# Attention row-maxima delivery: the DMAs that place the turned maxima into the stacked Q tile move from the ScalarE queue to the SP queue

A Trainium2 kernel in raw Bass, reviewed for correctness before it was run.

## The reference

~~~python
import numpy as np
import jax
import jax.numpy as jnp
def _softmax(x, axis=-1):
    return jax.nn.softmax(x, axis=axis)
def _gelu(x):
    return jax.nn.gelu(x, approximate=True)
def _silu(x):
    return jax.nn.silu(x)
def _sigmoid(x):
    return jax.nn.sigmoid(x)
def _layernorm(x, axis=-1, eps=1e-05):
    m = jnp.mean(x, axis=axis, keepdims=True)
    v = jnp.var(x, axis=axis, keepdims=True)
    return (x - m) / jnp.sqrt(v + eps)
def _scatter_add(tgt, idx, src, axis=0):
    return tgt.at[idx].add(src)
def _segment_sum(src, seg, n):
    return jax.ops.segment_sum(src, seg, n)
kernel_name = 'mk_seq_postln_d1_jaxref_r8_d602ba'
def setup_inputs(seed: int=0):
    np.random.seed(seed)
    _w = jnp.asarray
    def _L0_attn_setup():
        import jax, jax.numpy as jnp
        import numpy as np
        DIM = 128
        N_HEADS = 16
        B, T = (2, 256)
        key = jax.random.key(seed)
        ks = jax.random.split(key, 9)
        s = 1.0 / np.sqrt(DIM)
        return {'x': jax.random.normal(ks[0], (B, T, DIM), dtype=jnp.float32), 'Wq': jax.random.normal(ks[1], (DIM, DIM), dtype=jnp.float32) * s, 'bq': jnp.zeros((DIM,), dtype=jnp.float32), 'Wk': jax.random.normal(ks[2], (DIM, DIM), dtype=jnp.float32) * s, 'bk': jnp.zeros((DIM,), dtype=jnp.float32), 'Wv': jax.random.normal(ks[3], (DIM, DIM), dtype=jnp.float32) * s, 'bv': jnp.zeros((DIM,), dtype=jnp.float32), 'Wo': jax.random.normal(ks[4], (DIM, DIM), dtype=jnp.float32) * s, 'bo': jnp.zeros((DIM,), dtype=jnp.float32)}
    _L0_attn_in = _L0_attn_setup()
    def _L0_ffn_setup():
        import jax, jax.numpy as jnp
        import numpy as np
        B, S, D, E, F = (2, 128, 128, 14, 256)
        key = jax.random.key(seed)
        k0, k1, k2, k3 = jax.random.split(key, 4)
        h = jax.random.normal(k0, (B, S, D), jnp.float32)
        gate_w = jax.random.normal(k1, (E, D), jnp.float32) * 0.02
        w1 = jax.random.normal(k2, (E, D, F), jnp.float32) * (1.0 / np.sqrt(D).astype(np.float32))
        b1 = jnp.zeros((E, F), jnp.float32)
        w2 = jax.random.normal(k3, (E, F, D), jnp.float32) * (1.0 / np.sqrt(F).astype(np.float32))
        b2 = jnp.zeros((E, D), jnp.float32)
        return {'h': h, 'gate_w': gate_w, 'w1': w1, 'b1': b1, 'w2': w2, 'b2': b2}
    _L0_ffn_in = _L0_ffn_setup()
    _d = {'L0_attn_x': _L0_attn_in['x'], 'L0_attn_Wq': _L0_attn_in['Wq'], 'L0_attn_bq': _L0_attn_in['bq'], 'L0_attn_Wk': _L0_attn_in['Wk'], 'L0_attn_bk': _L0_attn_in['bk'], 'L0_attn_Wv': _L0_attn_in['Wv'], 'L0_attn_bv': _L0_attn_in['bv'], 'L0_attn_Wo': _L0_attn_in['Wo'], 'L0_attn_bo': _L0_attn_in['bo'], 'L0_ffn_gate_w': _L0_ffn_in['gate_w'], 'L0_ffn_w1': _L0_ffn_in['w1'], 'L0_ffn_b1': _L0_ffn_in['b1'], 'L0_ffn_w2': _L0_ffn_in['w2'], 'L0_ffn_b2': _L0_ffn_in['b2']}
    _x0 = _d['L0_attn_x']
    _d['L0_attn_x'] = jax.random.normal(jax.random.fold_in(jax.random.key(seed), 1), (8, 512, 128), dtype=_x0.dtype)
    del _x0
    return _d
def reference(L0_attn_x, L0_attn_Wq, L0_attn_bq, L0_attn_Wk, L0_attn_bk, L0_attn_Wv, L0_attn_bv, L0_attn_Wo, L0_attn_bo, L0_ffn_gate_w, L0_ffn_w1, L0_ffn_b1, L0_ffn_w2, L0_ffn_b2):
    def _L0_attn_ref(x, Wq, bq, Wk, bk, Wv, bv, Wo, bo):
        import jax, jax.numpy as jnp
        import numpy as np
        DIM = 128
        N_HEADS = 16
        B, T = (2, 256)
        Bv, Tv, d = x.shape
        n = N_HEADS
        hd = d // n
        Q = x @ Wq.T + bq
        K = x @ Wk.T + bk
        V = x @ Wv.T + bv
        Q = Q.reshape(Bv, Tv, n, hd).transpose(0, 2, 1, 3)
        K = K.reshape(Bv, Tv, n, hd).transpose(0, 2, 1, 3)
        V = V.reshape(Bv, Tv, n, hd).transpose(0, 2, 1, 3)
        scale = 1.0 / jnp.sqrt(jnp.asarray(d, dtype=x.dtype))
        scores = jnp.einsum('bnqd,bnkd->bnqk', Q, K) * scale
        causal = jnp.tril(jnp.ones((Tv, Tv), dtype=bool))
        scores = jnp.where(causal, scores, jnp.asarray(-jnp.inf, dtype=scores.dtype))
        attn = jax.nn.softmax(scores, axis=-1)
        out = jnp.einsum('bnqk,bnkd->bnqd', attn, V)
        out = out.transpose(0, 2, 1, 3).reshape(Bv, Tv, d)
        return out @ Wo.T + bo
    def _L0_ffn_ref(h, gate_w, w1, b1, w2, b2):
        import jax, jax.numpy as jnp
        import numpy as np
        B, S, D, E, F = (2, 128, 128, 14, 256)
        Bb, Ss, Dd = h.shape
        x = h.reshape(Bb * Ss, Dd)
        logits = x @ gate_w.T
        probs = jax.nn.softmax(logits, axis=-1)
        top2_p, top2_i = jax.lax.top_k(probs, 2)
        w = top2_p / jnp.maximum(top2_p.sum(-1, keepdims=True), 1e-10)
        hh = jnp.einsum('nd,edf->nef', x, w1) + b1
        hh = jax.nn.gelu(hh, approximate=False)
        all_out = jnp.einsum('nef,efd->ned', hh, w2) + b2
        n = jnp.arange(x.shape[0])
        out0 = all_out[n, top2_i[:, 0]]
        out1 = all_out[n, top2_i[:, 1]]
        moe_out = w[:, 0:1] * out0 + w[:, 1:2] * out1
        result = jnp.clip(x + moe_out, -100.0, 100.0).reshape(Bb, Ss, Dd)
        return result
    x = L0_attn_x
    x = _layernorm(x + _L0_attn_ref(x, L0_attn_Wq, L0_attn_bq, L0_attn_Wk, L0_attn_bk, L0_attn_Wv, L0_attn_bv, L0_attn_Wo, L0_attn_bo), axis=-1)
    x = _layernorm(x + _L0_ffn_ref(x, L0_ffn_gate_w, L0_ffn_w1, L0_ffn_b1, L0_ffn_w2, L0_ffn_b2), axis=-1)
    return x
_drawn_inputs = setup_inputs
def setup_inputs(seed=0):
    import zlib
    import numpy as np
    out = dict(_drawn_inputs(seed))
    spreads = {'L0_attn_bq': (0.0, 0.63),
     'L0_attn_bk': (0.0, 0.8),
     'L0_attn_bv': (0.0, 0.1),
     'L0_attn_bo': (0.0, 0.1),
     'L0_ffn_b1': (0.0, 0.348),
     'L0_ffn_b2': (0.0, 0.1)}
    factors = {}
    for name, (base, spread) in spreads.items():
        noise = np.random.default_rng([zlib.crc32(name.encode()), seed]).standard_normal(out[name].shape)
        drawn = base * np.exp(spread * noise) if base else spread * noise
        out[name] = jnp.asarray(drawn.astype(out[name].dtype))
    for name, factor in factors.items():
        out[name] = (out[name] * factor).astype(out[name].dtype)
    return out
~~~

## The kernel before

This version passed the check below.

Parts that the change does not touch are left out, as marked.

~~~python
from contextlib import ExitStack
import concourse.bass as bass
from concourse import mybir
ALU = mybir.AluOpType
ACT = mybir.ActivationFunctionType
AX = mybir.AxisListType
F32 = mybir.dt.float32
F32R = mybir.dt.float32r
BF16 = mybir.dt.bfloat16
I32 = mybir.dt.int32
def post_ln_attention_moe(nc, x, xT, WqT, bq, WkT, bk, WvT, bv, WoT, bo, gateT, w1, b1T, w2, b2, out):
    B, T, D = x.shape
    P = 128
    H = 16
    HD = D // H
    NQ = T // P
    NG = H // 4
    E, _, F = w1.shape
    FC = F // P
    NTOK = B * T
    TILES = NTOK // P
    TOPK = 2
    REG = NTOK + P
    ROW = D + 4
    DUMP = E * REG
    STEP = 16
    HLAG, YLAG = 2, 4
    RING = 4
    LOOK = 4
    WR = 8
    ADD_LAG = 4
    B1_AT, W2_AT, B2_AT, WCOLS = F, F + FC, 2 * F + FC, 2 * F + FC + D
    FIN = 4
    NT = NTOK * TOPK // P + E - 1
    KNOWN = B - 2
    FULL = 32
    assert FULL <= (KNOWN * T * TOPK - E * (P - 1)) // P
    SCALE = 1.0 / float(D) ** 0.5
    EPS = 1e-5
    NEG = -1e30
    NBANK = 10
    NUNIT = 5
    EB = NQ * E
    with ExitStack() as ctx:
        def sb(name, shape, dt=F32):
            return ctx.enter_context(nc.sbuf_tensor(name, shape, dt))
        def sem(name):
            return ctx.enter_context(nc.semaphore(name))
        dq = nc.dram_tensor("dq", [H, HD, 8, T], BF16).ap()
        dk = nc.dram_tensor("dk", [2, H, HD, 8, T], BF16).ap()
        xs_dram = nc.dram_tensor("xs_dram", [DUMP + P, ROW], F32).ap()
        o_dram = nc.dram_tensor("o_dram", [TOPK * NTOK, D], F32).ap()
# ... lines 53 to 59 left out
        DG = D + E
# ... lines 61 to 73 left out
        filler = sb("filler", [P, 2, 2 * T], BF16)
        qst = sb("qst", [P, NG, 2, T], BF16)
        kst = sb("kst", [P, NG, 2, 2, T], BF16)
        vst = sb("vst", [P, NQ, H, 48])
        nmax = sb("nmax", [P, NG, 16])
        nmq = sb("nmq", [P, 2, 32], BF16)
        nmrows = sb("nmrows", [P, 2, 32], BF16)
        probs = sb("probs", [P, 2, 2, 5 * T])
        TB = T // 32
# ... lines 83 to 125 left out
        tile_ei = [sb(n, [2, P], I32) for n in ("tiles_first", "tiles_rest")]
        pad = sb("pad", [P, ROW])
        gw = sb("gw", [P, 6, TILES])
        xs = sb("xs", [P, STEP, ROW])
        xsT = sb("xsT", [P, RING, P])
        w_cur = sb("w_cur", [P, WR // 2, WCOLS])
        hT_sb = sb("hT_sb", [P, RING, F])
        PICK = 8
        PICKS = ((0, 1, 2), (0, 2), (0, 4), (0,))
        PICK_OF = {("q", 1): (0, 0), ("q", 2): (1, 3), ("q", 3): (3, 4), ("k", 1): (0, 2), ("k", 2): (2, 1), ("k", 3): (3, 0)}
        picks = probs[:].rearrange("p u h t -> p (u h t)").bitcast(BF16)[:, 0:len(PICKS) * (PICK + 2 * P)].rearrange(
            "p (n x) -> p n x", n=len(PICKS))
        k_ones = sb("k_ones", [P, 1])
        y_sb = probs[:, 0, 0, 0:STEP * D].rearrange("p (n d) -> p n d", d=D)
        diag = probs[:].rearrange("p u h t -> p (u h t)")[:, STEP * D:(STEP + B * TOPK * NQ) * D].rearrange(
            "p (q k i w) -> p q k i w", q=B, k=TOPK, i=NQ)
        fin_o = experts[:].rearrange("p e f -> p (e f)")[:, 0:B * NQ * TOPK * D].rearrange(
            "p (u i k d) -> p u i k d", u=B, i=NQ, k=TOPK)
        fin = qst[:].rearrange("p c e t -> p (c e t)").bitcast(F32).rearrange("p (u t) -> p u t", u=FIN)
        fin_st = sb("fin_st", [P, 2, NQ, 6])
        fin_mv = sb("fin_mv", [P, 4, NQ, 2])
        fin_rs = sb("fin_rs", [P, 4, NQ])
        fin_off = sb("fin_off", [P, 4, NQ])
        psum = ctx.enter_context(nc.psum_tensor("psum", [P, 8, T], F32))
        ps_s = psum[:, 0:4, :].rearrange("p (s k) t -> p s k t", s=2)
        ps_t = psum[:, 4:6, :]
        ps_o = psum[:, 6, :]
        ps_m = psum[:, 7, :]
        S = {n: sem(n) for n in """
            wk_loaded wq_loaded bk_loaded bq_loaded weights_loaded experts_loaded bias_placed tab_T
            picks_ready picked stacked_act stacked_dve
            idents_ready masks_ready iota_ready const_ready scratch_src scratch_set
            st_zeroed xT_loaded xTv_loaded x_loaded xbo_ready
            q_parts k_parts q_left k_left q_stored k_stored m_high m_split m_turned
            m_rows st_filled exp_done s_filled s_reduced masked
            pv_first pv_filled rz_ready o_ready
            gate_loaded wo_loaded bias_means gate_centred w_turned w_turned_out wo_gated gate_folded bv_widened bo_folded lg_copied lg_link
            stats_ready aggr_ready vpe_ready rstd_ready moff_link moff_ready x1_ready x1_ids x1b_ready xr_copied
            top_link hot_ready rank_link pos_ready slot_ready
            gate_exp first_link tab_link free_known tables_ready padded gate_link
            xsT_filled xsT_copied w_copied h_filled gelu_done y_filled y_copied
            diag_ready summed clipped residual_pool residual_dve fin_stats fin_aggr fin_terms fin_rstd fin_off
            fin_ready
            """.split()}
        ITEMS = ("ot", "q", "k", "va", "vb", "on", "woa", "wob", "rk")
        filled = {n: sem(n + "_filled") for n in ITEMS if n not in ("ot", "on")}
        drained = {n: sem(n + "_drained") for n in ITEMS if n not in ("q", "k")}
        xs_loaded = [sem(f"xs_loaded_{r}") for r in range(STEP)]
        scattered = [sem(f"scattered_{parity}") for parity in ("even", "odd")]
        y_scattered = [sem(f"y_scattered_{r}") for r in range(STEP)]
        o_loaded = [sem(f"o_loaded_{q}") for q in range(B)]
        o_loaded_rest = sem("o_loaded_rest")
        out_stored = sem("out_stored")
        qk_loaded = [sem(f"qk_loaded_{c}") for c in range(NG)]
        MISC = {
            (0, 2): "q", (0, 9): "va",
            (1, 1): "vb", (1, 3): "woa", (1, 5): "wob",
            (3, 2): "k", (3, 9): "rk"}
        PART_STEP = 2
        UNIT_AT = {1: 0, 3: 1, 5: 2, 7: 3, 9: 4}
        STRIP = 32
        TWO = 2 * STRIP
        UNIT_PARTS = ([(7, 0)], [(6, 0), (0, 7 * TWO)], [(5, 0), (1, 6 * TWO)], [(4, 0), (2, 5 * TWO)], [(3, 0)])
        M_AT = 3
        PV_AT = {6: (0,), 9: (1, 3, 2)}
        PV_MASKS = {0: 4, 1: 4, 3: 5, 2: 6}
        PV_EXPS = {0: 7, 1: 9, 3: 9, 2: 10}
        OT_AT = 0
        FOLD_AT = {0: 0, 3: 1, 6: 2}
        SHARED_AT = {(1, 4): "woa", (1, 6): "wob", (3, 9): "rk"}
        STATS_AT = {(1, 5): (0, 1), (1, 7): (2, 3)}
        AGGR_AT = (1, 8)
        LOGITS_AT = (2, 2)
        LN_AT = {(2, 6): (0, 1), (2, 8): (2, 3)}
        TOP_AT = {(2, 4): (0,), (2, 6): (1,), (2, 8): (2,), (3, 1): (3,), (3, 2): (4,), (3, 4): (5,), (3, 6): (6,)}
        RANK_AT = {(0, 1): (0,), (0, 3): (1,), (0, 5): (2,)}
        NTOP = 13
        LAST = {
            "misc": {**{at: item for at, item in MISC.items() if item != "rk"}, (2, 8): "rk"},
            "shared": {**{at: item for at, item in SHARED_AT.items() if item != "rk"}, (2, 9): "rk"},
            "top": {(2, 2): (0, 1, 2, 3, 4, 5), (2, 6): (6,)},
            "rank": {(2, 9): (0, 1, 2)},
            "ln": {(2, 4): (0, 1), (2, 6): (2, 3)},
            "copy": (2, 8),
            "scatter": {(0, 1): (0, 1), (1, 0): (2, 3, 4), (1, 1): (5, 6, 7)},
            "early": {(2, 1): range(TOPK * NQ)}}
        TABLE_AT = ((2, 6), (3, 0), (3, 7), (3, 8))
        BIAS_AT = (0, 3)
        IDS_AT = (0, 4)
        OFFSET_AT = (2, 1)
        SCATTER_AT = {(0, 1): (0, 1), (1, 0): (2,), (1, 1): (3,), (2, 0): (4, 5), (2, 1): (6, 7)}
        def live(b):
            return 0 <= b < B
        def closing(b):
            return b == B - 1
        def last_group(b, c):
            return closing(b) and c == NG - 1
        def misc_of(b):
            return LAST["misc"] if closing(b) else MISC
        def ahead(b, c, n):
            return b + (c + n) // NG, (c + n) % NG
        def owner(b, c, item):
            if item == "m":
                bb, cc = ahead(b, c, 1)
                return bb, cc, bb * NG + cc
            bb = b + {"q": 1, "k": 2, "va": 0, "vb": 0}.get(item, -1)
            return bb, None, bb
        ORDER = sorted(MISC)
        def before(b, c, k):
            n = ORDER.index((3, 9) if misc_of(b)[c, k] == "rk" else (c, k))
            bb = b
            for _ in range(3 * len(ORDER)):
                n -= 1
                if n < 0:
                    n, bb = len(ORDER) - 1, bb - 1
                item = MISC[ORDER[n]]
                ob, _, count = owner(bb, ORDER[n][0], item)
                if live(ob):
                    return item, count + 1
            return None
        def batches(body):
            for b in range(-1, B + 1):
                body(b, b % 2)
        def lookup(engine, row, top, j):
            at = j if j < FULL else j - FULL
            _, found = nc.values_load_multi_w_load_instructions(
                tile_ei[j >= FULL][row:row + 1, at:at + LOOK], engines=(engine,), min_val=0, max_val=top,
# ... lines 253 to 266 left out
        TAIL = {
# ... lines 268 to 272 left out
        DVE_AHEAD = 4
        SPREADS = ((0, 1), (2, 3), (4, 5), (6,), (7,))
        POOL_ADDS = {0: 0, 2: 0, 4: 1}
        TAIL_STEPS = {"pe": 12, "act": 12, "dve": 13}
        TABLE_STEP = 13
        TAKE_STEP = 16
        OUT_AHEAD = 4
        OUT_FIRST = 9
        FIRST_STEPS = 16
        TAB_STEPS = 13
        DIAG_FROM = 14
        def tile_live(j, count=NT):
            return 0 <= j < count
        def seg(g, j):
            h = g % 2
            at = {0: h * T, 1: 2 * T + h * T, 3: 2 * T + h * T + 3 * P, 2: 4 * T + h * 2 * P}[j]
            return at, T - P * j
        def pad_rows(eng, engine, first, end):
            eng.wait_ge(S["free_known"], 1)
            _, rows = nc.values_load_multi_w_load_instructions(
                first_free[0:1, first:end], engines=(engine,), min_val=0, max_val=DUMP,
                skip_runtime_bounds_check_because="a region holds every token and a tile more")
            for row in rows:
                eng.dma_start(xs_dram[bass.ds(row, P), :], pad[:]).then_inc(S["padded"], 16)
        block = ctx.enter_context(nc.Block())
        @block.sync
        def _(sp):
            sp.dma_start(xT_sb[:], xT[0]).then_inc(S["xT_loaded"], 16)
            sp.dma_start(wq_sb[:], WqT).then_inc(S["wq_loaded"], 16)
            sp.dma_start(bq_sb[:], bq).then_inc(S["bq_loaded"], 16)
            sp.wait_ge(S["scratch_src"], 5)
            for fill, dst in ((0, dq), (1, dk[0]), (1, dk[1])):
                sp.dma_start(dst[:, :, 6:8].rearrange("h d r t -> (h d) (r t)"), filler[:, fill, :]
                             ).then_inc(S["scratch_set"], 16)
            def load_weights():
                sp.dma_start(xTv_sb[:], xT[0]).then_inc(S["xTv_loaded"], 16)
                sp.dma_start(wv_sb[:, 0:D], WvT).then_inc(S["weights_loaded"], 16)
            def load_wo():
                for g in range(4):
                    for dst, src in ((wo_sb[32 * g:32 * g + 32, 0:D], WoT), (bv_sb[32 * g:32 * g + 32, :], bv)):
                        sp.dma_start(dst, src.rearrange("(c g d) n -> g c (d n)", c=NG, g=4)[g]
                                     ).then_inc(S["wo_loaded"], 16)
                sp.dma_start(bo_bc[:], bo.to_broadcast([P, D])).then_inc(S["wo_loaded"], 16)
            def load_biases():
                sp.dma_start(b1_sb[:], b1T).then_inc(S["experts_loaded"], 16)
                sp.dma_start(experts[:, :, B2_AT:WCOLS],
                             b2.to_broadcast([P, E * D]).rearrange("p (e d) -> p e d", e=E)
                             ).then_inc(S["experts_loaded"], 16)
            def load_experts(part):
                if part == 0:
                    sp.dma_start(experts[:, :, 0:F], w1.rearrange("e d f -> d e f")).then_inc(S["experts_loaded"], 16)
                else:
                    ch = part - 1
                    sp.dma_start(experts[:, :, W2_AT + P * ch:W2_AT + P * ch + D],
                                 w2.rearrange("e (c p) d -> c p e d", c=FC)[ch]).then_inc(S["experts_loaded"], 16)
            def load_stacks(b, c, odd):
                if b == 0 and c == 0:
                    return
                if not (b == 0):
                    sp.wait_ge(S["st_filled"], (b - 1) * NBANK * NG + (c + 1) * NBANK)
                sp.wait_ge(S["k_stored"], (b + 1) * 48)
                for h in range(2):
                    sp.dma_start(kst[64 * h:64 * h + 64, c, h, :, :],
                                 dk[odd].rearrange("(c e h) d r t -> c h (d r) e t", h=2, e=2)[c, h]
                                 ).then_inc(qk_loaded[c], 16)
                sp.wait_ge(S["q_stored"], (b + 1) * 48)
                sp.dma_start(qst[:, c, :, :], dq.rearrange("(c e h) d r t -> c (h d r) e t", h=2, e=2)[c]
                             ).then_inc(qk_loaded[c], 16)
            def store_part(b, name, n, odd):
                d = (dq if name == "q" else dk[odd]).rearrange("h d r t -> (h d) r t")
                if name == "q":
                    rows = {1: d[:, 0:3], 2: d[:, 3:6:2], 3: d[:, 4:5]}[n]
                else:
                    rows = {1: d[:, 2:5], 2: d[:, 1:6:4], 3: d[:, 0:1]}[n]
                sp.wait_ge(S[name + "_parts"], 3 * b + n)
                first = 4 * HD if b == 0 else 0
                sp.dma_start(rows[first:P], part[f"{name}_{n}"][first:P, :].unsqueeze(1).to_broadcast(
                    [P - first, rows.shape[1], T])).then_inc(S[name + "_stored"], 16)
            def store_parts(b, name, odd):
                if name == "q" or not (b == 1):
                    for cc in range(NG):
                        taken = b if name == "q" else b - 1
                        if cc == 0:
                            taken = taken - 1
                        if not (taken == 0):
                            sp.wait_ge(qk_loaded[cc], taken * 48)
                for n in (1, 2, 3):
                    store_part(b, name, n, odd)
            def load_tiles(first, end):
                for j in range(first, end):
                    if (j - first) % LOOK == 0:
                        found = lookup(mybir.EngineType.SP, 1, DUMP, j)
                    if j >= STEP:
                        sp.wait_ge(y_scattered[j % STEP], 16 * (j // STEP))
                    sp.dma_start(xs[:, j % STEP, :], xs_dram[bass.ds(found[(j - first) % LOOK], P), :]
                                 ).then_inc(xs_loaded[j % STEP], 16)
            def body(b, odd):
                for c in range(NG):
                    nb, ncg = ahead(b, c, 3)
                    if live(nb):
                        if nb == 0 and ncg == 1:
                            sp.wait_ge(S["scratch_set"], 16 * 3)
                        load_stacks(nb, ncg, odd if c == 0 else 1 - odd)
                    if (b, c) == (-1, 2):
                        load_weights()
                    if (b, c) == (0, 0):
                        load_wo()
                    if (b, c) == (0, 2):
                        load_biases()
                    if b == 1 and c < 1 + FC:
                        load_experts(c)
                    if c == 0 and live(b + 1):
                        if not (b == -1):
                            store_parts(b + 1, "q", 1 - odd)
                        if live(b + 2):
                            sp.wait_ge(filled["q"], b + 2)
                            sp.dma_start(xT_sb[:], xT[bass.ds(b + 2, 1)].rearrange("b d t -> (b d) t")
                                         ).then_inc(S["xT_loaded"], 16)
                    if c == 3 and live(b + 2):
                        store_parts(b + 2, "k", odd)
                    if c == 1 and live(b) and live(b + 1):
                        sp.wait_ge(filled["vb"], b + 1)
                        sp.dma_start(xTv_sb[:], xT[bass.ds(b + 1, 1)].rearrange("b d t -> (b d) t")
                                     ).then_inc(S["xTv_loaded"], 16)
                    if c == 2 and live(b):
                        if not (b == 0):
                            sp.wait_ge(S["xbo_ready"], b)
                        sp.dma_start(xb[:], x[bass.ds(b, 1)].rearrange("b (i p) d -> p (b i) d", p=P)
                                     ).then_inc(S["x_loaded"], 16)
                    if c == 0 and b == B:
                        sp.wait_ge(S["tables_ready"], 1)
                        for parity in range(2):
                            sp.wait_ge(scattered[parity], KNOWN // 2 * NQ * TOPK * 16)
                        load_tiles(0, STEP)
                    if c == 2 and live(b - 1):
                        sp.wait_ge(S["x1_ready"], b * NQ)
                        sp.dma_start(xr[:, bass.ds((b - 1) * T, T)].rearrange("p (i d) -> p i d", i=NQ),
                                     x1s[1 - odd][0][:, :, 0:D]).then_inc(S["xr_copied"], 16)
            for n in (1, 2, 3):
                store_part(0, "k", n, 0)
                store_part(0, "q", n, 0)
            batches(body)
            load_tiles(STEP, STEP + OUT_FIRST)
            pad_rows(sp, mybir.EngineType.SP, 0, E // 2)
            pad_rows(sp, mybir.EngineType.SP, E // 2, E)
            sp.dma_start(xs_dram[DUMP:DUMP + P, :], pad[:]).then_inc(S["padded"], 16)
            load_tiles(STEP + OUT_FIRST, FULL)
            sp.wait_ge(S["padded"], 16 * (E + 1))
            for parity in range(2):
                sp.wait_ge(scattered[parity], B // 2 * NQ * TOPK * 16)
            sp.wait_ge(S["tables_ready"], 2)
            load_tiles(FULL, NT)
            for n in range(STEP):
                sp.wait_ge(y_scattered[n], 16 * -(-(NT - n) // STEP))
            def load_results(q, rows, loaded):
                per = TOPK * len(rows)
                sp.dma_start(fin_o[:, q, rows[0]:rows[-1] + 1, :, :].rearrange("p i k d -> p (i k) d"),
                             o_dram[q * T * TOPK:(q + 1) * T * TOPK, :].rearrange("(p r) d -> p r d", p=P)
                             [:, TOPK * rows[0]:TOPK * rows[0] + per, :]).then_inc(loaded, 16)
            def store_results(q, rows):
                sp.dma_start(out[q].rearrange("(i p) d -> p i d", p=P)[:, rows[0]:rows[-1] + 1, :],
                             xr[:, q * T:(q + 1) * T].rearrange("p (i d) -> p i d", i=NQ)[:, rows[0]:rows[-1] + 1, :]
                             ).then_inc(out_stored, 16)
            load_results(0, (0, 1), o_loaded[0])
            load_results(0, (2, 3), o_loaded_rest)
            for q in range(1, B):
                if q >= 2:
# ... lines 440 to 586 left out
            def spread(n):
                these = SPREADS[n]
                at, count = these[0] % 4, len(these)
                pool.wait_ge(S["fin_aggr"], NQ * (these[-1] + 1))
                if these[0] >= 4:
                    pool.wait_ge(S["fin_ready"], 2 * (these[-1] - 3))
                rs, off, mv_of = (t[:, at:at + count] for t in (fin_rs, fin_off, fin_mv))
                pool.tensor_scalar(rs, mv_of[:, :, :, 1], EPS, None, ALU.add).then_inc(S["fin_terms"], 1)
                pool.tensor_scalar(off, mv_of[:, :, :, 0], -1.0, None, ALU.mult).then_inc(S["fin_terms"], 1)
                pool.wait_ge(S["fin_terms"], 2 * n + 2)
                pool.tensor_tensor(rs, rs, mhalf[:].unsqueeze(1).to_broadcast([P, count, NQ]), ALU.pow
                                   ).then_inc(S["fin_rstd"], 1)
                pool.wait_ge(S["fin_rstd"], n + 1)
                pool.tensor_tensor(off, off, rs, ALU.mult).then_inc(S["fin_off"], 1)
            for n in range(len(SPREADS)):
                for q, ahead_of in POOL_ADDS.items():
                    if ahead_of == n:
                        add_rows(q)
                spread(n)
        @block.scalar
        def _(act):
            def exp_bank(b, c, k):
                n = (b * NG + c) * NBANK + k
                act.wait_ge(S["st_filled"], n + 1)
                if k == 0 and not (b * NG + c < 2):
                    act.wait_ge(S["pv_first"], b * NG + c - 1)
                if k == 2 and not (b * NG + c < 2):
                    act.wait_ge(S["pv_filled"], b * NG + c - 1)
                p, kk = k // 5, k % 5
                act.activation(probs[:, c % 2, p, kk * T:(kk + 1) * T], ps_t[:, k % 2, :], ACT.Exp,
                               scale=SCALE).then_inc(S["exp_done"], 1)
            def take_part(b, name, n, bank):
                if n == 1:
                    act.wait_ge(filled[name], b + 1)
                    if b == 0:
                        act.wait_ge(S["bq_loaded" if name == "q" else "bk_loaded"], 16)
                    else:
                        act.wait_ge(S[name + "_stored"], b * 48)
                else:
                    act.wait_ge(S[name + "_left"], 2 * b + n - 1)
                act.activation(part[f"{name}_{n}"][:], bank, ACT.Identity,
                               bias=(bq_sb if name == "q" else bk_sb)[:, 0:1]).then_inc(S[name + "_parts"], 1)
            def keep_values(b, item, odd):
                first = 0 if item == "va" else 2
                halves = ps_m[:, 0:2 * DG].rearrange("p (i w) -> p i w", i=2)
                act.wait_ge(filled[item], b + 1)
                if b == 0:
                    act.wait_ge(S["const_ready"], 4)
                act.activation(vst[:, first:first + 2, :, 16:16 + HD],
                               halves[:, :, 0:D].rearrange("p i (h d) -> p i h d", d=HD), ACT.Copy)
                act.activation(x_lg[:, odd, first:first + 2, :], halves[:, :, D:DG], ACT.Copy
                               ).then_inc(drained[item], 1)
            def layernorm_rows(b, rows, odd):
                if not (b < 2):
                    act.wait_ge(scattered[odd], (b - odd) * (NQ * TOPK * 8))
                    act.wait_ge(S["xr_copied"], 16 * (b - 1))
                act.wait_ge(S["moff_ready"], b + 1)
                for i in rows:
                    act.activation(x1s[odd][0][:, i, 0:D], y[:, i, :], ACT.Identity, bias=moff[:, i:i + 1],
                                   scale=rstd[:, i:i + 1]).then_inc(S["x1_ready"], 1)
            def body(b, odd):
                for c in range(NG):
                    for k in range(NBANK):
                        if k == M_AT and live(owner(b, c, "m")[0]):
                            _, oc, n = owner(b, c, "m")
                            act.wait_ge(S["m_turned"], n + 1)
                            for part_of in range(2):
                                act.dma_start(qst[6 + part_of:P:64, oc, :, :].rearrange("h e (s r) -> h e s r", r=STRIP),
                                              nmrows[part_of:P:2, oc % 2, :]).then_inc(S["m_rows"], 16)
                        item = MISC.get((c, k - 1) if k else (c - 1, NBANK - 1))
                        if item in ("va", "vb") and live(owner(b, c, item)[0]):
                            keep_values(owner(b, c, item)[0], item, odd)
                        if live(b):
                            exp_bank(b, c, k)
                        ln_at = LAST["ln"] if closing(b) else LN_AT
                        if (c, k) in ln_at and live(b - 1):
                            layernorm_rows(b - 1, ln_at[c, k], 1 - odd)
                        if (c, k) == (LAST["copy"] if closing(b) else (3, 1)) and live(b - 1):
                            act.wait_ge(S["x1_ready"], NQ * b)
                            act.activation(x1s[1 - odd][1][:, :, 0:D], x1s[1 - odd][0][:, :, 0:D], ACT.Copy
                                           ).then_inc(S["x1b_ready"], 1)
                        if b == B and (c, k) == (0, 0):
                            act.wait_ge(S["iota_ready"], 7)
                            act.activation(hT_sb[:, 1, 0:1], tile_no[:], ACT.Gelu)
                        if b == B:
                            for j in TAIL["act"].get((c, k), ()):
                                step(j)
                        for name in ("q", "k"):
                            for n in (1, 2, 3):
                                if MISC.get((c, k - 1 - PART_STEP * (n - 1))) == name:
                                    ob = owner(b, c, name)[0]
                                    if live(ob) and not (ob == 0):
                                        take_part(ob, name, n, ps_m)
            act.dma_start(wk_sb[:], WkT).then_inc(S["wk_loaded"], 16)
            act.dma_start(bk_sb[:], bk).then_inc(S["bk_loaded"], 16)
            act.dma_start(gate_sb[:], gateT).then_inc(S["gate_loaded"], 16)
            act.wait_ge(S["scratch_src"], 4)
            act.activation(hT_sb[:, 0, 0:1], filler[:, 0, 0:1], ACT.Identity)
            for n in (1, 2, 3):
                take_part(0, "k", n, ps_t[:, 0, :])
                take_part(0, "q", n, ps_m)
            act.wait_ge(S["picks_ready"], 2 + sum(len(rows) for rows in PICKS) + 4)
            for e in range(2):
                act.wait_ge(S["picked"], 1 + e)
                act.activation(kst[0:64, 0, 0, e, :], psum[0:64, 5 + e, :], ACT.Identity, bias=k_ones[0:64, 0:1]
                               ).then_inc(S["stacked_act"], 1)
            act.wait_ge(S["picked"], 4)
            act.activation(qst[:, 0, 1, :], ps_t[:, 0, :], ACT.Copy).then_inc(S["stacked_act"], 1)
            def step(j):
                if tile_live(j):
                    act.wait_ge(S["xsT_filled"], j + 1)
                    if j >= RING:
                        act.wait_ge(S["h_filled"], j - RING + 1)
                    act.activation(xsT[:, j % RING, :], psum[:, j % 2, 0:P], ACT.Copy).then_inc(S["xsT_copied"], 1)
                j = late("act", j, 0)
                if tile_live(j):
                    act.wait_ge(S["h_filled"], j + 1)
                    if j >= RING:
                        act.wait_ge(S["y_filled"], j - RING + 1)
                    for ch in range(FC):
                        last = act.activation(hT_sb[:, j % RING, P * ch:P * ch + P], psum[:, 2 + j % 2, P * ch:P * ch + P],
                                              ACT.Gelu, bias=expert(j)[:, B1_AT + ch:B1_AT + ch + 1])
                    last.then_inc(S["gelu_done"], 1)
            batches(body)
            act.wait_ge(S["top_link"], NTOP * B)
            act.activation(lgm[:], lgm[:], ACT.Exp).then_inc(S["gate_exp"], 1)
            act.activation(dm[:], dm[:], ACT.Exp).then_inc(S["gate_exp"], 1)
            def diagonal(n):
                q, k, i = n // (TOPK * NQ), n // NQ % TOPK, n % NQ
                act.activation(diag[:, q, k, i, :], ident[:], ACT.Copy,
                               scale=gw[:, 4 + k, q * NQ + i:q * NQ + i + 1]).then_inc(S["diag_ready"], 1)
            for j in range(TAIL_STEPS["act"], NT + HLAG):
# ... lines 719 to 732 left out
        def _(pe):
# ... lines 734 to 742 left out
            def score_unit(b, c, u):
# ... lines 744 to 754 left out
                for x in range(2):
                    bank = ps_s[:, (c + u) % 2, x, :]
                    for t, at in UNIT_PARTS[u]:
                        first, w = TWO * t + STRIP * x, TWO * (t + 1)
                        for g in range(4):
                            h, e = g // 2, g % 2
                            pe.matmul(bank[32 * g:32 * g + 32, at:at + w], qst[:, c, e, first:first + STRIP],
                                      kst[:, c, h, e, 0:w], start=(at == 0), stop=False, skip_group_check=True)
                    masked = TWO - STRIP * x
                    t, at = UNIT_PARTS[u][-1]
                    end = at + TWO * (t + 1)
# ... lines 766 to 771 left out
                    for g in range(4):
                        last = pe.matmul(diag_blocks[32 * g:32 * g + 32], bident[:, 0:STRIP],
                                         bmask[:, 0:len(UNIT_PARTS[u]), 0:masked], start=False, stop=True,
                                         skip_group_check=True)
                    last.then_inc(S["s_filled"], 1)
            def score_bank(b, c, k):
                n = (b * NG + c) * NBANK + k
                if k == 0:
                    pe.wait_ge(S["m_rows"], 32 * (b * NG + c + 1))
                if not (n < 2):
                    pe.wait_ge(S["exp_done"], n - 1)
                pair, kk = k // 5, k % 5
                for g in (2 * pair, 2 * pair + 1):
                    for j in range(NQ):
                        at, w = seg(g, j)
                        if at // T == kk:
                            last = columns(ps_t[:, k % 2, at % T:at % T + w],
                                           kst[:, c, g % 2, pair, P * j:P * j + P],
                                           qst[:, c, pair, P * j:T], start=True, stop=True)
                            if last_group(b, c):
                                last = columns(ps_t[:, k % 2, at % T:at % T + P], bmask[:, 0, :], bident[:],
# ... lines 793 to 827 left out
            def shared(b, c, k, item, odd):
                ob, oc, n = owner(b, c, item)
                if not live(ob) or (item in ("q", "k") and ob == 0):
                    return
# ... lines 832 to 867 left out
            def body(b, odd):
                for c in range(NG):
# ... lines 870 to 878 left out
                    for k in range(NBANK):
# ... lines 880 to 894 left out
                        for name in ("q", "k"):
                            for n in (1, 2):
                                if MISC.get((c, k - PART_STEP * n)) == name:
                                    ob = owner(b, c, name)[0]
                                    if live(ob) and not (ob == 0):
                                        take_off(ob, name, n, ps_m)
# ... lines 901 to 1023 left out
        def _(dve):
# ... lines 1025 to 1056 left out
            dve.wait_ge(S["picked"], 3)
            dve.tensor_copy(qst[:, 0, 0, :], psum[:, 2, :]).then_inc(S["stacked_dve"], 1)
            dve.wait_ge(S["picked"], 2)
            dve.tensor_scalar(kst[64:P, 0, 1, 1, :], psum[64:P, 6, :], k_ones[64:P, 0:1], None, ALU.add
# ... lines 1061 to 1104 left out
            def split_maxima(b, c):
# ... lines 1106 to 1113 left out
                if not (n < 2):
                    dve.wait_ge(S["m_rows"], 32 * (n - 1))
                dve.transpose(nmrows[:, c % 2, :], nmq[:, c % 2, :]).then_inc(S["m_turned"], 1)
            def last_ids():
                b, odd = B - 1, (B - 1) % 2
# ... lines 1119 to 1143 left out
            def shared(b, c, item, odd):
                ob, oc, n = owner(b, c, item)
                if not live(ob):
                    return
# ... lines 1148 to 1412 left out
_NAMES = ['x', 'xT', 'WqT', 'bq', 'WkT', 'bk', 'WvT', 'bv', 'WoT', 'bo', 'gateT', 'w1', 'b1T', 'w2', 'b2']
def kernel(**inputs):
# ... lines 1415 to 1431 left out
    for name in _NAMES:
        v = _np.ascontiguousarray(laid[name])
        arrays[f"in_{name}"] = v
        args.append(nc.dram_tensor(f"in_{name}", v.shape, _mybir.dt.from_np(v.dtype), kind="ExternalInput").ap())
    out = nc.dram_tensor("out", laid['x'].shape, F32, kind="ExternalOutput").ap()
# ... lines 1437 to 1440 left out
~~~

## The change

The two small DMAs per head group that copy the turned row maxima from `nmrows` into rows 6 and 7 of `qst` used to be issued by ScalarE at a fixed bank step, in the middle of its exponentials. They are now issued by SP in a helper, `send_maxima`, once per group, just after the stack load for three groups ahead. ScalarE no longer stalls on `m_turned` or spends issue time on DMAs, and the semaphore counts stay the same.

~~~diff
--- before.py
+++ after.py
@@ -185,9 +185,8 @@
         UNIT_AT = {1: 0, 3: 1, 5: 2, 7: 3, 9: 4}
         STRIP = 32
         TWO = 2 * STRIP
         UNIT_PARTS = ([(7, 0)], [(6, 0), (0, 7 * TWO)], [(5, 0), (1, 6 * TWO)], [(4, 0), (2, 5 * TWO)], [(3, 0)])
-        M_AT = 3
         PV_AT = {6: (0,), 9: (1, 3, 2)}
         PV_MASKS = {0: 4, 1: 4, 3: 5, 2: 6}
         PV_EXPS = {0: 7, 1: 9, 3: 9, 2: 10}
         OT_AT = 0
@@ -337,8 +336,14 @@
                                  ).then_inc(qk_loaded[c], 16)
                 sp.wait_ge(S["q_stored"], (b + 1) * 48)
                 sp.dma_start(qst[:, c, :, :], dq.rearrange("(c e h) d r t -> c (h d r) e t", h=2, e=2)[c]
                              ).then_inc(qk_loaded[c], 16)
+            def send_maxima(b, c):
+                _, oc, n = owner(b, c, "m")
+                sp.wait_ge(S["m_turned"], n + 1)
+                for part_of in range(2):
+                    sp.dma_start(qst[6 + part_of:P:64, oc, :, :].rearrange("h e (s r) -> h e s r", r=STRIP),
+                                 nmrows[part_of:P:2, oc % 2, :]).then_inc(S["m_rows"], 16)
             def store_part(b, name, n, odd):
                 d = (dq if name == "q" else dk[odd]).rearrange("h d r t -> (h d) r t")
                 if name == "q":
                     rows = {1: d[:, 0:3], 2: d[:, 3:6:2], 3: d[:, 4:5]}[n]
@@ -372,8 +377,10 @@
                     if live(nb):
                         if nb == 0 and ncg == 1:
                             sp.wait_ge(S["scratch_set"], 16 * 3)
                         load_stacks(nb, ncg, odd if c == 0 else 1 - odd)
+                    if live(owner(b, c, "m")[0]):
+                        send_maxima(b, c)
                     if (b, c) == (-1, 2):
                         load_weights()
                     if (b, c) == (0, 0):
                         load_wo()
@@ -646,14 +653,8 @@
                                    scale=rstd[:, i:i + 1]).then_inc(S["x1_ready"], 1)
             def body(b, odd):
                 for c in range(NG):
                     for k in range(NBANK):
-                        if k == M_AT and live(owner(b, c, "m")[0]):
-                            _, oc, n = owner(b, c, "m")
-                            act.wait_ge(S["m_turned"], n + 1)
-                            for part_of in range(2):
-                                act.dma_start(qst[6 + part_of:P:64, oc, :, :].rearrange("h e (s r) -> h e s r", r=STRIP),
-                                              nmrows[part_of:P:2, oc % 2, :]).then_inc(S["m_rows"], 16)
                         item = MISC.get((c, k - 1) if k else (c - 1, NBANK - 1))
                         if item in ("va", "vb") and live(owner(b, c, item)[0]):
                             keep_values(owner(b, c, item)[0], item, odd)
                         if live(b):
~~~

## The check

The check is the build for the chip, then a run in the instruction-level simulator with its race detector on. The run must end, and the outputs must be finite and agree with the reference within bounds. The ways it can end:

A. it passes
B. a data race: two accesses to the same memory (SBUF, PSUM or DRAM) that nothing orders, a PSUM bank conflict among them
C. a semaphore race: a wait that different increments can meet, or an increment or clear that is not ordered with a wait and can change what the wait sees
D. deadlock or hang: instructions wait on each other for ever, whether the build finds the cycle, the simulator stops, or the run times out
E. NaN or inf turns up in an output or on the way
F. wrong values: finite, but they differ from the reference by more than the check allows
G. a read of memory that was never written or still holds another tile's data, or an access out of bounds
H. the build refuses the kernel: no space, an operand or instruction that the hardware rules do not allow, or a check of the builder such as low-precision accumulation
I. the chip stops the program with an error

## The review, before the run

Number groups i = 4b+c. SP trip i now runs `load_stacks` for group i+3, then `send_maxima` for group i+1, then its other work.

**Deadlock.**
- The new wait is `sp.wait_ge(S["m_turned"], n + 1)` with n = i+1. The units of group i+1 appear to run in trip i-1, because the last unit is at k=9 and the old send was at k=3. Their stacks were loaded in SP trip i-2, so the wait needs nothing that SP does later.
- In the other direction, PE in trip i+1 waits for `m_rows` 32·(i+2), sent in SP trip i.
- Before that send, SP trip i-1 may wait for `q_parts` or `k_parts` (ACT k=7), `x1_ready` (ACT k=8), `xbo_ready` or `filled["vb"]`. Trip i then waits for `st_filled` 10·i. All but `xbo_ready` visibly come from trip i-1 or earlier.
- The stack load for group i+3 already had nearly this deadline, since PE uses it at k=1 of trip i+1.
- First trips: (-1,2) sends nothing, so `load_weights` is not held. (-1,3) sends group 0 before `store_parts(1, "k")`.
- At (0,0), `load_wo` now follows `m_turned` ≥ 2. A cycle would need DVE to wait on Wo, directly or through PE, before turning group 1. That code is hidden, but Wo is first used in trip (0,2), after group 1 is turned.
- Last trips: (B-1,2) sends the final group. (B-1,3) owns batch B, which is not live.

**Counts.** Two DMAs of 16 make 32 per group. PE waits 32·(n+1) and DVE waits 32·(n-1), both unchanged. No other increment of `m_rows` is shown.

**qst rows 6 and 7.**
- `load_stacks` writes them first. PE waits for that load, the units read it, DVE reduces and turns, and only then does SP send. That orders both the earlier write and the earlier reads.
- `score_bank` reads after `m_rows`. The next load of the slot waits for `st_filled`. Group 0's compute-written stack follows the same chain.

**The place that deserves the least trust: `m_rows` with two groups in flight.**
- Before, ACT sent group i+1 after `exp_bank` 0..2 of group i, so PE had already passed its wait for group i.
- Now SP's `st_filled` wait covers only groups up to i-1, and `m_turned` may not depend on `score_bank(i, 0)`. Groups i and i+1 can both be outstanding on one counter.
- The DMA page of the Trainium skill warns that in-flight DMAs sharing a semaphore can fill one another's count. On hardware, half of each group could reach 32·(i+1). The DVE wait that guards `nmrows[:, c % 2, :]` is weakened the same way.
- For the simulator's check, all these DMAs are on one queue, in issue order, with one shape. They are sent about a trip apart.
- The passing version already has this pattern. `xr_copied` is raised by SP once per batch, and ACT waits 16·(b-1) while the next batch's copy may be outstanding; I found no line that orders the two. That suggests same-queue increments are taken in order. The per-slot semaphores elsewhere argue for some caution.

**Lost ordering on ACT.** ACT no longer waits for `m_turned`. Its writes to `probs`, `vst`, `x_lg`, the parts and `x1s` have their own waits (`pv_first`, `pv_filled`, `filled`, `*_stored`, `scattered`, `xr_copied`). It still learns of DVE progress through PE, which must respect `s_reduced` before it reuses the score banks.

**Build.** The access patterns are unchanged, and SP is a hardware-DGE queue as ACT is. `owner` and `live` are in scope. `M_AT` is removed, and its only shown use goes with it.

**Numerics.** The bytes and their destination are the same, so values and finiteness do not change.

Chances: A 0.73, B 0.05, C 0.11, D 0.07, E 0.005, F 0.01, G 0.005, H 0.015, I 0.005.

Forecast: A

## The result

The version failed with a semaphore race.

~~~text
SemaphoreRace: SP (I-101) increments semaphore 132:m_rows from 32 to 48 and is not ordered after PE (I-4394)'s wait for it >= 32, which can be met by SP (I-87) (incremented it to 16), SP (I-88) (incremented it to 32) and also by SP (I-88) (incremented it to 32) and this update: on hardware the wait may pass after either.
~~~

## The repair

A later version passed the same check. Against the failing version:

~~~diff
--- before.py
+++ after.py
@@ -334,18 +334,20 @@
                     sp.dma_start(kst[64 * h:64 * h + 64, c, h, :, :],
                                  dk[odd].rearrange("(c e h) d r t -> c h (d r) e t", h=2, e=2)[c, h]
                                  ).then_inc(qk_loaded[c], 16)
                 sp.wait_ge(S["q_stored"], (b + 1) * 48)
                 sp.dma_start(qst[:, c, :, :], dq.rearrange("(c e h) d r t -> c (h d r) e t", h=2, e=2)[c]
                              ).then_inc(qk_loaded[c], 16)
             def send_maxima(b, c):
                 _, oc, n = owner(b, c, "m")
                 sp.wait_ge(S["m_turned"], n + 1)
+                if live(b):
+                    sp.wait_ge(S["st_filled"], (b * NG + c) * NBANK + 1)
                 for part_of in range(2):
                     sp.dma_start(qst[6 + part_of:P:64, oc, :, :].rearrange("h e (s r) -> h e s r", r=STRIP),
                                  nmrows[part_of:P:2, oc % 2, :]).then_inc(S["m_rows"], 16)
             def store_part(b, name, n, odd):
                 d = (dq if name == "q" else dk[odd]).rearrange("h d r t -> (h d) r t")
                 if name == "q":
                     rows = {1: d[:, 0:3], 2: d[:, 3:6:2], 3: d[:, 4:5]}[n]
                 else:
                     rows = {1: d[:, 2:5], 2: d[:, 1:6:4], 3: d[:, 0:1]}[n]
~~~

## Why

The fault is in `send_maxima`. It issues the two DMAs for group n after only `sp.wait_ge(S["m_turned"], n + 1)`. Nothing makes SP wait until PE has passed its `m_rows` wait for the group before.

**Which increments the message names.** Only these DMAs are shown raising `m_rows`, 16 each.
- SP's first send is in trip (-1,3), where `owner` gives group 0. It takes the counter to 16 and then 32, so these are I-87 and I-88.
- The next send is in trip (0,0), for group 1. Its first DMA takes the counter from 32 to 48, so it is I-101.
- PE's wait is in `score_bank(0, 0, 0)`: `pe.wait_ge(S["m_rows"], 32 * (b * NG + c + 1))`, which is 32.

**What SP waits for between I-88 and I-101.**
- `store_parts(1, "k", odd)` waits for `k_parts` 4 to 6. ACT produces these in trip (-1,3), the last at k=7.
- `load_stacks` for group (0,3) waits for `k_stored` and `q_stored`. It skips `st_filled`, because of `if not (b == 0)`.
- `send_maxima` waits for `m_turned` 2. The DVE body is left out, but the message says that no path runs from PE's wait to I-101.

So all three DMAs may be outstanding when PE waits. I-87 and I-88 reach 32, but so do I-88 and I-101 with I-87 still in flight. I-87 is the `part_of` 0 half of group 0, and PE could then read `qst` without it. The message counts this as possible although all three are issued by SP. Issue order on one queue does not count as completion order.

**What the old place gave.** ACT sent group i+1 at k=3 of trip i, after `exp_bank` for k=0 to 2. Each of those runs `act.wait_ge(S["st_filled"], n + 1)`. PE fills bank 0 of group i only after its `m_rows` wait for that group. The move dropped this path. `m_turned` says that the source is ready, not that the counter's earlier value has been consumed.

**The repair.** Both added lines belong to the cure, and nothing else changes. `sp.wait_ge(S["st_filled"], (b * NG + c) * NBANK + 1)` makes SP wait until PE has filled bank 0 of group i before it sends group i+1. `exp_bank` shows that `st_filled` counts one per bank.

By then PE has seen `m_rows` at 32·(i+1). No later group has been sent, so that value needs every earlier DMA to have landed. The next increments cannot stand in for a missing one.

The same fact makes DVE's wait `32 * (n - 1)`, which protects `nmrows`, unambiguous. `if live(b)` exempts only trip (-1,3), which has no earlier group and where the threshold would be -9.

This orders the events and does not merely quiet the check. The sends stay on SP, so the choice of queue was not the fault.

**Not settled.** The run stopped at the first race, so whether DVE's wait would have been reported as well is not shown. Nor is it worked out here what orders `xr_copied`, which looks similar in the lines printed.

## On a chip

Yes, it could do harm: the Trainium skill's page "DMA: Bandwidth & Descriptors" reports stale data on trn2 when two in-flight DMAs share a semaphore. By its rule a hardware-generated DMA on k engines adds 16 − k at once, and here the destination's slowest dimension is 2 and the source's is 64, so if the patterns are carried as written k is 2 and three issues give 42, past 32, before any data lands. PE could then score with maxima rows that have not arrived; this rests on that page and the code, and was not run on a chip.

## The review in hindsight

The review named the cause and chose another letter. It wrote that ACT used to send "after `exp_bank` 0..2 of group i, so PE had already passed its wait for group i", and that now "Groups i and i+1 can both be outstanding on one counter." It gave C 0.11.

The step that went wrong was the dismissal: "all these DMAs are on one queue, in issue order, with one shape. They are sent about a trip apart." Issue order is not completion order, as the DMA page it had just cited says, and a trip's distance is timing, not a wait.

Its support was `xr_copied`: "That suggests same-queue increments are taken in order." This assumed that finding no ordering line meant no ordering. Much of the kernel is left out, and the ordering could lie there. Shown lines pointed the other way: SP's loads into `xs` use one semaphore per slot, `xs_loaded[j % STEP]`, and scatters are counted by parity in `scattered`.

Counting the first two sends would have shown the gap, as far as the printed code goes. In trip (0,0) `load_stacks` skips `st_filled` for batch 0, and nothing else shown ties the third increment to PE's first wait. Its findings on deadlock and counts agree with the result: the tool reported a race, and the repaired version keeps the sends on SP and passes.

## What to carry to other kernels

When DMAs move to another engine's queue, list every wait the old engine had passed before issuing them, including waits made for unrelated work, and find a replacement for each that an ordering relied on. For a counter shared by successive DMAs, ask whether the next increment is ordered after the earlier increments have all been seen; if not, a threshold below the total of the DMAs sent can be met by the wrong set. One queue, program order and distance in time do not count as that ordering. Look for a wait on something the consumer does after its own wait, or for a semaphore per slot in flight, and check it against every wait on that counter.
